# A change to a kernel

A Trainium2 kernel in raw Bass. Each change is traced through the code before it is run; then its result is given, and at the end why.

## The inputs

From the reference program:

~~~python
kernel_name = 'mk_adaln_d2_jaxref_r4_3f2461'
~~~

The reference program's inputs, by name, type and shape:

~~~text
L0_attn_query: float32 [8, 512, 256]
L0_attn_W_Q: float32 [16, 256, 1]
L0_attn_W_K: float32 [16, 256, 1]
L0_attn_W_V: float32 [16, 256, 64]
L0_attn_W_O: float32 [256, 64, 16]
L0_ffn_router_w: float32 [256, 4]
L0_ffn_router_b: float32 [4]
L0_ffn_w1: float32 [4, 256, 1024]
L0_ffn_w3: float32 [4, 256, 1024]
L0_ffn_w2: float32 [4, 1024, 256]
L0_c: float32 [8, 256]
L0_wmod: float32 [256, 1536]
L1_attn_w_qkvw: float32 [256, 1024]
L1_attn_w_out: float32 [256, 256]
L1_ffn_Wr: float32 [256, 8]
L1_ffn_br: float32 [8]
L1_ffn_W1: float32 [8, 256, 1024]
L1_ffn_W2: float32 [8, 1024, 256]
L1_c: float32 [8, 256]
L1_wmod: float32 [256, 1536]
~~~

## The kernel

This version passes the check below. Parts that the changes do not touch are left out, as marked.

~~~python
import math
import concourse.bass as bass
from concourse import mybir
fp32 = mybir.dt.float32
i32 = mybir.dt.int32
f16 = mybir.dt.float16
ALU = mybir.AluOpType
ACT = mybir.ActivationFunctionType
AX = mybir.AxisListType
B, S, D = 8, 512, 256
T = B * S
NT = T // 128
PI = math.pi
BIGW = 39680
class Sem:
    def __init__(self, sem):
        self.sem, self.n = sem, 0
    def up(self, by):
        self.n += by
        return (self, self.n)
class Queue:
    def __init__(self, name):
        self.name, self.items, self.done, self.seen = name, [], None, {}
    def wait(self, *tokens):
        most = {}
        def collect(ts):
            for t in ts:
                if isinstance(t, list):
                    collect(t)
                elif t is not None:
                    most[t[0]] = max(most.get(t[0], 0), t[1])
        collect(tokens)
        for sem, n in most.items():
            if self.seen.get(sem, 0) < n:
                self.seen[sem] = n
                self.items.append(lambda e, s=sem.sem, n=n: e.wait_ge(s, n))
    def __call__(self, f, *after, mark=True):
        self.wait(*after)
        if not mark:
            self.items.append(f)
            return None
        t = self.done.up(1)
        self.items.append(lambda e, f=f, s=t[0].sem: f(e).then_inc(s, 1))
        return t
    def dma(self, sem, out, in_, *after):
        self.wait(*after)
        t = sem.up(16)
        self.items.append(lambda e: e.dma_start(out, in_).then_inc(sem.sem, 16))
        return t
    def scatter(self, sem, out, idx, in_, *after):
        self.wait(*after)
        t = sem.up(16)
        self.items.append(lambda e: e.indirect_dma_start(
            out, bass.IndirectOffsetOnAxis(idx, 0), in_, None).then_inc(sem.sem, 16))
        return t
    def gather(self, sem, out, in_, idx, *after):
        self.wait(*after)
        t = sem.up(16)
        self.items.append(lambda e: e.indirect_dma_start(
            out, None, in_, bass.IndirectOffsetOnAxis(idx, 0)).then_inc(sem.sem, 16))
        return t
    def play(self, e):
        for f in self.items:
            f(e)
class Ring:
    def __init__(self, bufs):
        self.bufs, self.free, self.i = bufs, [[] for _ in bufs], -1
    def next(self):
        self.i = (self.i + 1) % len(self.bufs)
        free, self.free[self.i] = self.free[self.i], []
        return self.bufs[self.i], free, self.free[self.i]
def program(nc, x_in, wqk_in, wv_in, wo_in, rw_in, rb_in, w1_in, w3_in, w2_in, c0_in, m0_in,
# ... lines 73 to 75 left out
    with ctx:
        def sb(name, shape, dt=fp32):
            return ctx.enter_context(nc.sbuf_tensor(name, shape, dt))
        def sem(name):
            return Sem(ctx.enter_context(nc.semaphore(name)))
        X = sb("X", [128, NT, D])
        BIG = sb("BIG", [128, BIGW])
# ... lines 83 to 90 left out
        MOD = sb("MOD", [8, 2, 6 * D])
# ... lines 92 to 99 left out
        ps = [ctx.enter_context(nc.psum_tensor(f"ps{i}", [128, 512], fp32)) for i in range(8)]
        def dram(name, shape, dt=fp32):
            return nc.dram_tensor(name, shape, dt, kind="Internal").ap()
        def shaped(v, shape):
            if len(shape) == 1:
                return v
            names = "abcdef"[:len(shape)]
            return v.rearrange(f"p ({' '.join(names)}) -> p {' '.join(names)}",
                               **{k: s for k, s in zip(names[1:], shape[1:])})
        def view(off, *shape, dt=None, parts=128):
            n = math.prod(shape)
            words = n // 2 if dt == f16 else n
            assert off + words <= BIGW, (off, shape)
            v = BIG[0:parts, off:off + words]
            return shaped(v.bitcast(dt) if dt is not None else v, shape)
        class Area:
            def __init__(self, start):
                self.at = start
            def __call__(self, *shape, dt=None, parts=128):
                v = view(self.at, *shape, dt=dt, parts=parts)
                n = math.prod(shape)
                self.at += (n + 1) // 2 if dt == f16 else n
                return v
            def ring(self, n, *shape, dt=None):
                return Ring([self(*shape, dt=dt) for _ in range(n)])
            def pair(self, *shape):
                return self(*shape, dt=f16), self(*shape, dt=f16)
            def pairs(self, n, *shape):
                return Ring([self.pair(*shape) for _ in range(n)])
        pe, dve, act, pool, sp = (Queue(n) for n in ("pe", "dve", "act", "pool", "sp"))
        def phase_sems(n):
            for q in (pe, dve, act, pool):
                q.done = sem(f"{q.name}_{n}")
        def now(*queues):
            return [(q.done, q.done.n) for q in (queues or (pe, dve, act, pool)) if q.done.n]
        def mm(out, lhsT, rhs, start, stop, *after, mark=False):
            return pe(lambda e: e.matmul(out, lhsT, rhs, start=start, stop=stop, skip_group_check=True),
                      *after, mark=mark)
        def mm3(out, lhs, rhs, start, stop, *after, mark=False):
            mm(out, lhs[0], rhs[0], start, False, *after)
            mm(out, lhs[0], rhs[1], False, False)
            return mm(out, lhs[1], rhs[0], False, stop, mark=mark)
        def tp(out, in_, *after, mark=False, n=128):
            return pe(lambda e: e.transpose(out, in_, ident[0:n, 0:n]), *after, mark=mark)
        def tp16(out, in_, *after, mark=False):
            return pe(lambda e: e.transpose(out, in_, ident16[:, :]), *after, mark=mark)
        def copy(q, out, in_, *after):
            if q is act:
                return act(lambda e: e.activation(out, in_, ACT.Copy), *after)
            return q(lambda e: e.tensor_copy(out, in_), *after)
        def tt(q, out, a, b, op, *after):
            return q(lambda e: e.tensor_tensor(out, a, b, op), *after)
        def split(pair, src, q_lo, *after):
            h = copy(act, pair[0], src, *after)
            return [h, tt(q_lo, pair[1], src, pair[0], ALU.subtract, h)]
        def bank(i, *shape, dt=None):
            n = math.prod(shape)
            if dt == f16:
                return shaped(ps[i][:, 0:n // 2].bitcast(f16), shape)
            return shaped(ps[i][:, 0:n], shape)
        def bc(ap, axis, n):
            a = ap.unsqueeze(axis)
            shape = list(a.shape)
            shape[axis] = n
            return a.broadcast_to(shape)
        def pipeline(n, stages, begin=0, end=None):
            steps = n + len(stages) - 1
            for t in range(begin, steps if end is None else min(end, steps)):
                for s in reversed(range(len(stages))):
                    if 0 <= t - s < n:
                        stages[s](t - s)
# ... lines 171 to 176 left out
        WM = area(2, 2, 6 * D)
        CS = area(2, D, parts=8)
        cT = area(2, 2, 8)
        GT = area(2, 2, D, parts=8)
# ... lines 181 to 184 left out
        def load_x(i):
            xt.append(sp.dma(l_x[i], X[:, 8 * i:8 * i + 8, :], xv[:, 8 * i:8 * i + 8, :]))
# ... lines 187 to 200 left out
        def affine(ap, cmp, fill, base, pattern, cm, *after):
            return pool(lambda e: e.affine_select(out=ap, in_=ap, compare_op=cmp, fill=fill, base=base,
                                                  pattern=pattern, channel_multiplier=cm), *after)
        def iota(ap, pattern, base=0, cm=0, *after):
            return pool(lambda e: e.iota(ap, pattern, base=base, channel_multiplier=cm,
                                         allow_small_or_imprecise_dtypes=True), *after)
# ... lines 207 to 223 left out
        def mod_columns(l):
            pc = bank(4, 4, 8)
            for blk in range(4):
                for k in range(2):
                    t_m = mm(pc[:, blk, :], WM[:, l, k, 128 * blk:128 * blk + 128], cT[:, l, k, :],
                             k == 0, k == 1, t_cT, t_wm[l], modt, mark=(k == 1))
            yield
            a = copy(dve, modT[:, l, :, :], pc, t_m)
            modt.append(dve(lambda e: e.tensor_scalar(modT[:, l, 2:4, :], modT[:, l, 2:4, :], 1.0, None, ALU.add), a))
        def mod_rows(l, j):
            for k in range(2):
                t_m = mm(ps[1 + j][0:8, :], cT[:, l, k, :], WM[:, l, k, 512 * j:512 * j + 512],
                         k == 0, k == 1, t_cT, t_wm[l], t_row[j], mark=(k == 1))
            yield
            t_row[j] = copy(dve, MOD[:, l, 512 * j:512 * j + 512], ps[1 + j][0:8, :], t_m)
        gview = MOD.rearrange("b l (u v d) -> b l u v d", u=2, v=3)[:, :, :, 2, :]
        cview = MOD.rearrange("b l (u v d) -> b l u v d", u=2, v=3)[:, :, :, 1, :]
        def mod_gates(l):
            g = gview[:, l]
            t1 = dve(lambda e: e.tensor_scalar(GT[:, l], g, -1.0, None, ALU.mult), t_row)
            t1 = tt(dve, GT[:, l], GT[:, l], g, ALU.max, t1)
            t1 = dve(lambda e: e.tensor_scalar(GT[:, l], GT[:, l], 0.25, None, ALU.max), t1)
            t2 = dve(lambda e: e.tensor_scalar(g, g, 0.0, 2.0, ALU.is_ge, ALU.mult), t1)
            t2 = dve(lambda e: e.scalar_tensor_tensor(out=g, in0=g, scalar=-1.0, in1=GT[:, l],
                                                      op0=ALU.add, op1=ALU.mult), t2)
            t_mods.append(dve(lambda e: e.tensor_scalar(cview[:, l], cview[:, l], 1.0, None, ALU.add), t2))
        bn_last = [None] * 4
        def tile_stats(i, *ready):
            r = i % 4
            a = dve(lambda e: e.bn_stats(bnst[:, r, :], X[:, i, :]), bn_last[r], *ready)
            bn_last[r] = dve(lambda e: e.bn_aggr(stat[:, i, :], bnst[:, r, :]), a)
            return bn_last[r]
        def rstd_of(i, j, *ready):
            a = dve(lambda e: e.tensor_scalar(rstd[:, i:j], stat[:, i:j, 1], 1e-5, None, ALU.add), *ready)
            a = act(lambda e: e.activation(rstd[:, i:j], rstd[:, i:j], ACT.Sqrt), a)
            return dve(lambda e: e.reciprocal(rstd[:, i:j], rstd[:, i:j]), a)
        def xnorm(dst, i, *after):
            return dve(lambda e: e.tensor_scalar(dst, X[:, i, :], stat[:, i, 0:1], rstd[:, i:i + 1],
                                                 ALU.subtract, ALU.mult), *after)
        def settled(i, y, t_rstd, n=8):
            a = tile_stats(i, y)
            if i % n == n - 1:
                t_rstd.extend([rstd_of(i + 1 - n, i + 1, a)] * n)
# ... lines 267 to 270 left out
            def first(n):
                xn, free, users = xn_ring.next()
                got[n] = xn, xnorm(xn, tiles[n], t_stats(tiles[n]), free), users
            def second(n):
                xn, a, users = got[n]
                bk, bfree, busers = banks.next()
                for k in range(2):
                    m = tp(bk[:, k * 128:(k + 1) * 128], xn[:, k * 128:(k + 1) * 128], a, bfree, mark=(k == 1))
                users.append(m)
                got[n] = bk, m, busers
# ... lines 281 to 295 left out
            def fourth(n):
                v, a, vusers = got[n]
                hi, lo, src = place(n, v)
                got[n] = hi, lo, src, copy(act, hi, src, a), vusers
            def fifth(n):
                hi, lo, src, a, vusers = got.pop(n)
                a = tt(lo_by[l], lo, src, hi, ALU.subtract, a)
                vusers.append(a)
                ends.append(a)
            return [first, second, third, fourth, fifth]
        def gates(l, which, bk, b, *after):
            return mm(bk[:, 0:256], sel[0:8, b, :], MOD[0:8, l, (2 + 3 * which) * D:(3 + 3 * which) * D],
                      True, True, t_mods[l], t_sel, *after, mark=True)
        def slab_list(l):
            E, ins = ((4, ((w1_in, 2), (w3_in, 2), (w2_in, 8))), (8, ((v1_in, 2), (v2_in, 8))))[l]
            return [(x, n, w[x].rearrange("(k p) n -> p k n", p=128), k) for x in range(E) for n, (w, k) in enumerate(ins)]
        WD = [dram("WD0", [128, 4 * 3 * 4096], f16), dram("WD1", [128, 8 * 2 * 4096], f16)]
# ... lines 313 to 319 left out
            def load(c):
                x, n, src, k, hf = todo[c]
                st, free, users = stage.next()
                got[c] = st, sp.dma(st_sem[c % 2], shaped(st, (k // 2, 2048 // k)),
                                    src[:, hf * k // 2:(hf + 1) * k // 2, :], free), users
# ... lines 325 to 340 left out
        QC = area(NT, 32)
        QS = area(NT, 32)
        TH = area(NT, 32)
        DN = TH[:, 0:16, :].rearrange("p a b -> p (a b)").rearrange("p (t n) -> p t n", n=16)
# ... lines 345 to 348 left out
        YG = area.ring(2, D)
        GB = area(8, D)
# ... lines 351 to 353 left out
        def x_stats(i):
            a = tile_stats(i, xt[i // 8])
            if i % 4 == 3:
                ts.extend([rstd_of(i - 3, i + 1, a)] * 4)
        for i in range(8):
            x_stats(i)
        for _ in mod_columns(0):
            pass
        t_w = []
        def weight(pair, a, b):
            t_w.extend(split([w.rearrange("p a b -> p (a b)") for w in pair], wst[:, a:b], dve, t_lw))
# ... lines 365 to 368 left out
        stages = norm_T(0, lambda n, v: (hTh[:, :, n * 128:(n + 1) * 128], hTl[:, :, n * 128:(n + 1) * 128], v),
                        (xn0, vr0), tr, lambda i: ts[i], range(NT), t_hT)
        qkp = [bank(i, 16, 32) for i in (0, 5)]
        t_qks = []
        def hT_of(i, k):
            return hTh[:, k, i * 128:(i + 1) * 128], hTl[:, k, i * 128:(i + 1) * 128]
        def qk_of(i):
            for k in range(2):
                m = mm3(qkp[i // 16][:, i % 16, :], hT_of(i, k), (Wqk[0][:, k, :], Wqk[1][:, k, :]),
                        k == 0, k == 1, t_hT[i], t_w, t_cT, mark=(k == 1))
            t_qks.append(m)
        grb = Ring([ps[1], ps[2], ps[3]])
        def gate_rows(b):
            bk, bfree, busers = grb.next()
            g = gates(0, 0, bk, b, t_row, bfree)
            yield
            a = copy(dve, GB[:, b, :], bk[:, 0:256], g)
            busers.append(a)
        def later(f, *args):
            yield
            f(*args)
# ... lines 390 to 395 left out
        stages = [stages[0], idle, *stages[1:4], idle, stages[4], idle, qk_of]
# ... lines 397 to 409 left out
        KVF = area.ring(2, 2, 1024)
        KVP = area.pairs(3, 2, 1024)
        cks = view(area.at, 2, 2, NT, 16, dt=f16)
        TM = area.ring(2, 2, 1024)
        HT = area.pairs(2, 8, 128)
# ... lines 415 to 419 left out
        vr.free = [list(modt), list(t_th)]
        tr2 = tr
        t_kv0 = now(pe, dve, act, pool)
        def heads_of(ap, n=8):
            return ap.rearrange("p (h e) -> p h e", e=64)
        def l0_values(i):
# ... lines 426 to 428 left out
            for hf in range(2):
# ... lines 430 to 433 left out
                for j, q in ((0, QC), (1, QS)):
# ... lines 435 to 439 left out
                    users.extend(s_)
                    ends.extend(s_)
            return kvp, ends, pusers
        vals = [l0_values(0)]
# ... lines 444 to 461 left out
        def l0_out(i, hd, t_hd, hd_users):
            ht, hfree, husers = HT.next()
            cp = []
            for q in range(2):
# ... lines 466 to 469 left out
                hd_users.append(a)
                s_ = split([h[:, 4 * q:4 * q + 4, :] for h in ht], bk[:, :].rearrange("p (j n) -> p j n", j=4), dve, a, hfree)
                busers.extend(s_)
                cp.append(s_)
            return ht, cp, husers
        def l0_proj(i, ht, cp, husers):
            bk, bfree, busers = vr.next()
            for j in range(8):
                m = mm3(bk[:, 0:256], [h[:, j, :] for h in ht], [w[:, j, :] for w in Wo],
                        j == 0, j == 7, cp[j // 4], bfree, mark=(j == 7))
            husers.append(m)
            yg, yfree, yusers = YG.next()
            y = tt(dve, yg, bk[:, 0:256], GB[:, i // 4, :], ALU.mult, m, yfree)
            busers.append(y)
            y = tt(dve, X[:, i, :], X[:, i, :], yg, ALU.add, y)
            yusers.append(y)
            return y
        t_x = []
        late = None
        steps = converter(0, stage, halves, pool)
        for i in range(NT):
            kv, ends, kusers = vals[i]
# ... lines 492 to 500 left out
            for j, q in ((0, QC), (1, QS)):
                for hf in range(2):
                    reads.append(tt(dve, heads_of(tm[:, j, hf * 512:hf * 512 + 512]), heads_of(ps[2 * j + hf][:, :]),
                                    bc(q[:, i, 8 * hf:8 * hf + 8], 2, 64), ALU.mult, m, tfree))
            if late is not None:
                got = l0_out(*late)
            if i + 2 < NT:
# ... lines 508 to 512 left out
                        for m2 in range(2):
                            end = j == 1 and hf == 1 and m2 == 1
                            m = mm(ps[2 * j + hf][:, :], atri[:, :], kv[m2][:, j, hf * 512:hf * 512 + 512], False, True,
                                   reads, t_atri, mark=end)
            kusers.append(m)
            t_hd = tt(dve, tm[:, 0], tm[:, 0], tm[:, 1], ALU.add, reads)
            if late is not None:
                settled(late[0], l0_proj(late[0], *got), t_x)
            late = (i, tm[:, 0], t_hd, tusers)
            if 2 <= i < 2 + len(steps):
                steps[i - 2]()
        got = l0_out(*late)
        settled(late[0], l0_proj(late[0], *got), t_x)
        t_conv = [[(s_, s_.n) for s_ in sv_sem]]
        def moe(l, E, CH, w_rt, b_rt, gated, ready, t_x, t_wd, outs, beside, feed=None):
            NS = CH * NT + E - 1
            nslab = 3 if gated else 2
            span = 2 * nslab * 2048
            HB = dram(f"HB{l}", [T, 2 * D], f16)
            YT = dram(f"YT{l}", [(CH * NT + NS) * 128, D])
            area = Area(E * span // 2)
            SL = [area(NT) for c in range(CH)]
            GV = [area(NT) for c in range(CH)]
            ei = area(NS).bitcast(i32)
            gi = area(NS).bitcast(i32)
            yi = area(NS).bitcast(i32)
            base = area.at
            l_r = sem(f"l_r{l}")
            RWf = area(2, E)
            RW = area.pair(2, E)
            RB = area(E)
            sp.dma(l_r, RWf, w_rt.rearrange("(k p) n -> p k n", p=128), ready)
            t_r = sp.dma(l_r, RB, b_rt.unsqueeze(0).broadcast_to([128, E]), ready)
            t_rw = split([w.rearrange("p a b -> p (a b)") for w in RW], RWf.rearrange("p a b -> p (a b)"), dve, t_r, ready)
            LG = area(NT, E)
            HR = area.ring(4, D)
            HP = area.ring(4, 2, D, dt=f16)
            HTR = area.ring(2, 4, 128, dt=f16)
            assert not l or area.at <= 35968
            HBv = HB.rearrange("(t p) d -> p t d", p=128)
            everything = now()
            trb = Ring([ps[6], ps[7]])
            trb.free = [list(everything) for _ in range(2)]
            scb = Ring([ps[4], ps[5]])
            scb.free = [list(everything) for _ in range(2)]
            lgp = bank(0, NT, E)
            l_hb = [sem(f"l_hb{l}_{i}") for i in range(4)]
            l_ew = sem(f"l_ew{l}")
            t_ew = []
            def weights_in(i):
                if l and i >= 20:
                    i = i + 1 if i < 31 else 20
                n = E * span // 32
                t_ew.append(sp.dma(l_ew, BIG16[:, i * n:(i + 1) * n], WD[l][:, i * n:(i + 1) * n], ready, t_wd,
                                   t_feed if i == 20 else None))
            def rows_T(src, *after):
                bk, bfree, busers = trb.next()
                b16 = shaped(bk[:, 0:256].bitcast(f16), (4, 128))
                for k in range(4):
                    m = tp16(b16[:, k, :], src[:, k * 128:(k + 1) * 128], *after, bfree, mark=(k == 3))
                return b16, m, busers
            got, t_lg, t_feed = {}, [], None
            def scale_rows(b):
                sc, sfree, susers = scb.next()
                got[f"sc{b}"] = sc, susers, mm(sc[:, :], sel[0:8, b, :], MOD[0:8, l, 3 * D:5 * D], True, True,
                                               t_mods[l], t_sel, sfree, mark=True)
            def h_rows(i):
                b = i // 4
                if i % 4 == 2 and b < 7:
                    scale_rows(b + 1)
                sc, susers, t_sc = got[f"sc{b}"]
                h, hfree, husers = HR.next()
                a = dve(lambda e: e.scalar_tensor_tensor(out=h, in0=X[:, i, :], scalar=stat[:, i, 0:1], in1=sc[:, 256:512],
                                                         op0=ALU.subtract, op1=ALU.mult), t_x[i], t_sc, hfree, ready)
                a = dve(lambda e: e.scalar_tensor_tensor(out=h, in0=h, scalar=rstd[:, i:i + 1], in1=sc[:, 0:256],
                                                         op0=ALU.mult, op1=ALU.add), a)
                if i % 4 == 3:
                    susers.append(a)
                got[i] = h, a, husers
            def h_split(i):
                h, a, husers = got[i]
                hp, pfree, pusers = HP.next()
                s_ = split((hp[:, 0, :], hp[:, 1, :]), h, pool, a, pfree)
                husers.extend(s_)
                flat = hp.rearrange("p a b -> p (a b)")
                pusers.append(sp.dma(l_hb[i % 4], HBv[:, i, :], flat, s_))
                if l == 0 and i >= 22:
                    weights_in(i - 22)
                if l and i < 19:
                    weights_in(i + 12)
                got[i] = flat, s_, pusers
            def h_turn(i):
                flat, s_, pusers = got[i]
                b16, m, busers = rows_T(flat, s_)
                pusers.append(m)
                got[i] = b16, m, busers
            def h_copy(i):
                b16, m, busers = got[i]
                ht, tfree, tusers = HTR.next()
                a = copy(act, ht, b16, m, tfree)
                busers.append(a)
                got[i] = ht, a, tusers
            def logits(i):
                ht, a, tusers = got.pop(i)
                for k in range(2):
                    m = mm3(lgp[:, i, :], (ht[:, k, :], ht[:, 2 + k, :]), [w[:, k, :] for w in RW], k == 0, k == 1,
                            a, t_rw, everything, mark=(k == 1))
                tusers.append(m)
                t_lg.append(m)
            scale_rows(0)
            stages = [h_rows, lambda i: None, h_split, lambda i: None, h_turn, h_copy, logits]
            if feed:
                for t in range(12):
                    next(feed)
                    weights_in(t)
                for t in range(NT + len(stages) - 1):
                    next(feed, None)
                    pipeline(NT, stages, t, t + 1)
                t_feed = now()
            else:
                pipeline(NT, stages)
                t_feed = None
            for i in range(len(t_ew), 32):
                weights_in(i)
            m = t_lg[-1]
            t_hb = [(s_, s_.n) for s_ in l_hb]
            cur = tt(dve, LG, lgp, bc(RB, 1, NT), ALU.add, m, t_r)
            late_words = area.at
            MX, W3, PR = area(NT), area(NT, E), area(NT, E)
            AL = area(NT, E, dt=f16)
            OH = [area(NT, E) for _ in range(CH)]
            dec = area(E)
            t_io = iota(dec, [[-1, E]], E, 0, ready)
            if CH == 2:
                cur = dve(lambda e: e.tensor_reduce(MX, LG, AX.X, ALU.max), cur)
# ... lines 648 to 651 left out
                cur = tt(dve, PR, PR, bc(MX, 2, E), ALU.mult, cur)
            else:
                cur = act(lambda e: e.activation(PR, LG, ACT.Sigmoid), cur)
            for c in range(CH):
# ... lines 656 to 663 left out
            if CH == 2:
# ... lines 665 to 668 left out
                cur = tt(dve, AL, OH[0], OH[1], ALU.add, cur)
            else:
                cur = copy(dve, AL, OH[0], cur)
            rk, ct = bank(1, NT, E), bank(2, NT, E)
# ... lines 673 to 691 left out
            PS_ = area(NT, E)
# ... lines 693 to 702 left out
            if l:
                dve.wait(now(pe, act, pool), t_hb)
            cmp_ = lap(NS, E)
            cur = tt(dve, cmp_, bc(ends_, 1, NS), bc(it128, 2, E), ALU.is_le, cur, t_it)
# ... lines 707 to 711 left out
            G = 8
# ... lines 713 to 750 left out
            HIN = area.ring(3, 2 * D, dt=f16)
            HTT = area.ring(2, 4, 128, dt=f16)
            UP = area.ring(2, 1024)
            UPT = area.pairs(1 if l else 2, 8, 128)
            YO = area.ring(2, D)
# ... lines 756 to 758 left out
            for q in (act, dve, pe, pool, sp):
                q.wait(everything, t_hb)
            wide = Ring([ps[0], ps[1], ps[2], ps[3]])
            trb = Ring([ps[6], ps[7]])
# ... lines 763 to 766 left out
            def reg(j):
                def f(e):
                    regs.pop(j - 3, None)
                    regs[j] = e.value_load(ei[0:1, j:j + 1], min_val=0, max_val=(E - 1) * span)
                pe.wait(t_ei, t_ew[-1])
                pe.items.append(f)
            def mm_w(out, lhs, j, at, n, start, stop, *after, mark=False):
                for p, (m, w) in enumerate(((0, 0), (0, 1), (1, 0))):
                    r = pe(lambda e, m=m, w=w, p=p: e.matmul(
                        out, lhs[m], BIG16[:, bass.ds(regs[j] + (w * nslab * 2048 + at), n)],
                        start=start and p == 0, stop=stop and p == 2, skip_group_check=True),
                        *after, mark=mark and p == 2)
                return r
            def fetch(j):
                h, hfree, husers = HIN.next()
                return h, pool.gather(l_hi[j % 3], h, HB, gi[:, j:j + 1], t_gi, t_hb, hfree), husers
            def turn(j, h, a, husers):
                b16, m, busers = rows_T2(h, a)
                husers.append(m)
                ht, tfree, tusers = HTT.next()
                a = copy(act, ht, b16, m, tfree)
                busers.append(a)
                return ht, a, tusers
            def rows_T2(src, *after):
                bk, bfree, busers = trb.next()
                b16 = shaped(bk[:, 0:256].bitcast(f16), (4, 128))
                for k in range(4):
                    m = tp16(b16[:, k, :], src[:, k * 128:(k + 1) * 128], *after, bfree, mark=(k == 3))
                return b16, m, busers
# ... lines 796 to 812 left out
            def u_T(u, parts, uusers):
                ut, tfree, tusers = UPT.next()
                cp = []
                for q in range(2):
# ... lines 817 to 820 left out
                    uusers.append(m)
                    s_ = split([h[:, 4 * q:4 * q + 4, :] for h in ut], bk[:, :].rearrange("p (j n) -> p j n", j=4),
                               dve, m, tfree)
                    busers.extend(s_)
                    cp.append(s_)
                return ut, cp, tusers
            def down(j, ut, cp, tusers):
                bk, bfree, busers = yb.next()
                for n in range(8):
                    m = mm_w(bk[:, 0:256], [h[:, n, :] for h in ut], j, (nslab - 1) * 2048 + 256 * n, 256, n == 0, n == 7,
                             cp[n // 4], bfree, mark=(n == 7))
                tusers.append(m)
                y, yfree, yusers = YO.next()
                a = copy(act, y, bk[:, 0:256], m, yfree)
                busers.append(a)
                yusers.append(pool.scatter(l_yo[j % 2], YT, yi[:, j:j + 1], y, a, t_yi))
            fetched = [fetch(0), fetch(1)]
            turned = turn(0, *fetched[0])
            reg(0)
            late = None
            if l == 0:
                steps = converter(1, st_, hv_, pool)
            for j in range(NS):
                ht, t_ht, tusers = turned
# ... lines 845 to 858 left out
                late = (u, (p0, p1), uusers)
                if l == 0 and j % 2 == 0 and j // 2 < len(steps):
                    steps[j // 2]()
            got = u_T(*late)
# ... lines 863 to 865 left out
            YI = area.ring(3, CH, 4, D)
            l_yi = [sem(f"l_yi{l}_{i}") for i in range(3)]
            gb = Ring([ps[3], ps[4], ps[5]])
            everything = now()
            if beside:
                phase_sems(2)
                next(beside)
            YTv = YT[0:CH * T, :].rearrange("(c t p) d -> p c t d", c=CH, p=128)
            got = {}
            def rows_in(g):
                gk, gfree, gusers = gb.next()
                t_g = gates(l, 1, gk, g, gfree, everything)
                y4, yfree, yusers = YI.next()
                for c in range(CH):
                    t_y4 = sp.dma(l_yi[g % 3], y4[:, c], YTv[:, c, 4 * g:4 * g + 4, :], t_ys, yfree, everything)
                got[g] = gk, t_g, gusers, y4, t_y4, yusers
            def combine(i):
                gk, t_g, gusers, y4, t_y4, yusers = got[i // 4]
                y = y4[:, 0, i % 4, :]
                a = act(lambda e: e.activation(y, y, ACT.Copy, scale=GV[0][:, i:i + 1]), t_y4)
                if CH == 2:
                    y2 = y4[:, 1, i % 4, :]
                    a = dve(lambda e: e.scalar_tensor_tensor(
                        out=y, in0=y2, scalar=GV[1][:, i:i + 1], in1=y, op0=ALU.mult, op1=ALU.add), a)
                a = tt(dve, y, y, gk[:, 0:256], ALU.mult, a, t_g)
                if i % 4 == 3:
                    gusers.append(a)
                a = tt(pool if l == 0 or i % 2 else dve, X[:, i, :], X[:, i, :], y, ALU.add, a)
                got[i + 100] = a
                if i % 4 == 3:
                    yusers.append(a)
                if l:
                    finished(i, a)
            def stats_in(i):
                if l == 0:
                    settled(i, got.pop(i + 100), outs)
            for g in range(3):
                rows_in(g)
            for i in range(NT + 1):
                if i < NT:
                    combine(i)
                if i % 4 == 3 and i // 4 + 3 < NT // 4:
                    rows_in(i // 4 + 3)
                if i:
                    stats_in(i - 1)
                if i >= 16 and beside:
                    next(beside)
        l_o = sem("l_o")
        ov = out.rearrange("(t p) d -> p t d", p=128)
        def finished(i, a):
            if i % 4 == 3:
                sp.dma(l_o, ov[:, i - 3:i + 1, :], X[:, i - 3:i + 1, :], a)
        def attention(t_x, before, t_x2):
            area = Area(0)
            HFh, HFl = area.pair(2, 2048)
            QK = area.ring(2, 16, 256)
            PB = area.ring(3, 2, 16, 64)
            Wq, Wu = area.pair(2, 1024), area.pair(2, 256)
            xnr, vr1 = area.ring(3, D), area.ring(3, 2, 128)
            SM = area.ring(4, 2, 16)
            RS = area.ring(1, 16, 16)
            wst = PB.bufs[0].rearrange('p q k f -> p (q k f)').rearrange('p (a b) -> p a b', a=2)
            wsu = PB.bufs[1].rearrange('p q k f -> p (q k f)')[:, 0:512].rearrange('p (a b) -> p a b', a=2)
            assert area.at <= 4 * 3 * 2048
            PV = area.ring(1, 2, 1024)
            ET = area.ring(2, 16, 16, 16)
            DF = area.ring(2, 2, 16, 16)
            OB = area.ring(2, 16, 64)
            xnr2 = Ring(xnr.bufs + [view(area.at + 256 * n, D) for n in range(4)])
            vr2 = Ring(vr1.bufs + [view(area.at + 256 * n, 2, 128) for n in range(4, 11)])
            OI, OIP, OIT = area.ring(4, D), area.ring(2, 2, D, dt=f16), area.ring(2, 4, 128, dt=f16)
            YG, GS = area.ring(2, D), area.ring(2, D)
            before = now()
            l_w1 = sem("l_w1")
            sp.dma(l_w1, wst, qkvw_in.rearrange("(k p) n -> p k n", p=128), before)
            t_w1 = sp.dma(l_w1, wsu, wout_in.rearrange("(k p) n -> p k n", p=128), before)
            for q in (dve, act, pool, pe):
                q.wait(before)
            flat = "p a b -> p (a b)"
            t_wq = split([w.rearrange(flat) for w in Wq], wst.rearrange(flat), pool, t_w1)
            t_wq += split([w.rearrange(flat) for w in Wu], wsu.rearrange(flat), pool, t_w1)
            OW = dram("OW", [T * 4, 64])
            tr = Ring([ps[6], ps[7]])
            qb = Ring([ps[0], ps[1]])
            sb_ = Ring([ps[2], ps[3], ps[4]])
            eb = Ring([ps[5]])
            l_ow = [sem(f"l_ow{i}") for i in range(8)]
            def place(n, v):
                h0, b = 4 * (n // 4), n % 4
                def at(h_):
                    return h_.rearrange("p k (h b t) -> p k h b t", h=16, b=4)[:, :, h0:h0 + 4, b, :]
                return at(HFh), at(HFl), v.rearrange("p k (h t) -> p k h t", h=4)
            t_read = [None] * 16
            def norms(bh):
                ends = []
                tiles = [16 * bh + 4 * (n % 4) + n // 4 for n in range(16)]
                return ends, norm_T(1, place, ((xnr, vr1), (xnr2, vr2))[bh], tr, lambda i: t_x[i], tiles, ends)
            def project(buf, h, ci, t_h):
                qk, free, t_cp = buf
                bk, bfree, busers = qb.next()
                for k in range(2):
                    m = mm3(bk[:, 0:256], (HFh[:, k, 128 * h:128 * h + 128], HFl[:, k, 128 * h:128 * h + 128]),
                            [w[:, k, 256 * ci:256 * ci + 256] for w in Wq], k == 0, k == 1,
                            t_h, bfree, t_wq, mark=(k == 1))
                a = copy(act, qk[:, h, :], bk[:, 0:256], m, free)
                busers.append(a)
                t_cp.append(a)
                t_read[h] = m
            def scores(qk, t_cp, q2, by=(pool, pool)):
                pb, pfree, pusers = PB.next()
                ms = []
                for q in range(2):
                    ms.append(tt(by[q], pb[:, q], bc(qk[:, 2 * q2 + q, 0:64], 1, 16), qk[:, :, 64:128], ALU.mult,
                                 t_cp, pfree, t_wq))
                bk, bfree, busers = sb_.next()
                pv = pb.rearrange("p q k (f d) -> p (q k f) d", d=4)
                for d in range(4):
                    m = mm(bk[:, :], ident[:, :], pv[:, :, d], d == 0, d == 3, ms, bfree, mark=(d == 3))
                pusers.append(m)
                return bk, m, busers
            def soft(et, efree, q2, bk, m, busers):
                s4 = bk[:, :].rearrange("p (q k f) -> p q k f", q=2, k=16)
                sm, sfree, susers = SM.next()
                df, dfree, dusers = DF.next()
                a = dve(lambda e: e.tensor_reduce(sm, s4.rearrange("p q k f -> p q f k"), AX.X, ALU.max), m, sfree)
                a = tt(dve, df, s4, bc(sm, 2, 16), ALU.subtract, a, dfree)
                busers.append(a)
                susers.append(a)
                a = act(lambda e: e.activation(et[:, :, 2 * q2:2 * q2 + 2, :].rearrange("p k q f -> p q k f"), df,
                                               ACT.Exp, scale=0.5), a, efree)
                dusers.append(a)
                return a
            def values(qk, q2, ob, ofree, et, a, by=(dve, dve)):
                pv, pfree, pusers = PV.next()
                ms = []
                for q in range(2):
                    ms.append(tt(by[q], pv[:, q].rearrange("p (f d k) -> p f d k", f=16, d=4),
                                 bc(et[:, :, 2 * q2 + q, :].rearrange("p k f -> p f k"), 2, 4),
                                 qk[:, :, 128:192].rearrange("p k (f d) -> p f d k", d=4), ALU.mult, a, pfree))
                o2 = ob[:, 2 * q2:2 * q2 + 2, :]
                r = dve(lambda e: e.tensor_reduce(o2, pv.rearrange("p q (n k) -> p (q n) k", k=16), AX.X, ALU.add), ms, ofree)
                pusers.append(r)
                return r, ms
            def totals(et, a):
                bk, bfree, busers = eb.next()
                for k in range(16):
                    m = mm(bk[:, 0:256], ident[:, :], et[:, k].rearrange("p q f -> p (q f)"), k == 0, k == 15,
                           a, bfree, mark=(k == 15))
                return bk, m, busers
            def finish(c, qk, qusers, ob, ousers, r, bk, m, busers):
                bh, ci = c // 4, c % 4
                rs, rfree, rusers = RS.next()
# ... lines 1018 to 1020 left out
                rusers.append(a)
                a = tt(dve, ob, ob, qk[:, :, 192:256], ALU.mult, a)
                qusers.append(a)
                for b in range(4):
# ... lines 1025 to 1030 left out
            def rs4(ob):
                return ob.rearrange("p q (f d) -> p q f d", d=4)
# ... lines 1033 to 1035 left out
            def w_load(i):
                oi, free, users = OI.next()
                got[i] = oi, sp.dma(l_oi[i % 4], oi, OWv[i], stored[i], free), users
            def w_split(i):
                oi, a, users = got[i]
                op_, pfree, pusers = OIP.next()
                s_ = split((op_[:, 0, :], op_[:, 1, :]), oi, pool, a, pfree)
                users.extend(s_)
                got[i] = op_.rearrange("p a b -> p (a b)"), s_, pusers
            def w_turn(i):
                fl, s_, pusers = got[i]
                bk, bfree, busers = tr.next()
                b16 = shaped(bk[:, 0:256].bitcast(f16), (4, 128))
                for k in range(4):
                    m = tp16(b16[:, k, :], fl[:, k * 128:(k + 1) * 128], s_, bfree, mark=(k == 3))
                pusers.append(m)
                got[i] = b16, m, busers
            def w_copy(i):
                b16, m, busers = got[i]
                ot, tfree, tusers = OIT.next()
                a = copy(act, ot, b16, m, tfree)
                busers.append(a)
                got[i] = ot, a, tusers
            def w_product(i):
                if i % 4 == 0:
                    gk, gfree, gusers = qb.next()
                    gs, sfree, susers = GS.next()
                    a = copy(act, gs, gk[:, 0:256], gates(1, 0, gk, i // 4, gfree), sfree)
                    gusers.append(a)
                    got["g"] = gs, susers, a
                ot, a, tusers = got[i]
                bk, bfree, busers = qb.next()
                for k in range(2):
                    m = mm3(bk[:, 0:256], (ot[:, k, :], ot[:, 2 + k, :]), [w[:, k, :] for w in Wu], k == 0, k == 1,
                            a, bfree, mark=(k == 1))
                tusers.append(m)
                got[i] = bk, m, busers, got["g"]
            def w_add(i):
                bk, m, busers, (gs, susers, t_g) = got.pop(i)
                yg, yfree, yusers = YG.next()
                y = tt(dve, yg, bk[:, 0:256], gs, ALU.mult, m, yfree, t_g)
                busers.append(y)
                if i % 4 == 3:
                    susers.append(y)
                y = tt((pool, dve)[i % 2], X[:, i, :], X[:, i, :], yg, ALU.add, y)
                yusers.append(y)
                got[i] = y
            def w_settle(i):
                settled(i, got.pop(i), t_x2, 4)
            w_stages = [w_load, lambda i: None, w_split, w_turn, w_copy, w_product, w_add, w_settle]
            stored = {}
            ends, stages = norms(0)
            bufs = [(*QK.next(), )]
            bufs[0] = (bufs[0][0], bufs[0][1], [], bufs[0][2])
            stages += [lambda n: None,
                       lambda n: [project(bufs[0][:3], h, 0, ends[0:n + 1]) for h in range(n - 3, n + 1)]
                       if n % 4 == 3 else None]
            for t in range(16 + len(stages) - 1):
                yield
                pipeline(16, stages, t, t + 1)
            everything = now()
            for r in (sb_, eb):
                r.free = [list(everything) for _ in r.bufs]
            for q in (dve, act):
                q.wait(everything)
            chunk, sc, sf = {}, {}, {}
            N = 64
            def do_scores(s_):
                if s_ < N:
                    qk, free, t_cp, qusers = bufs[s_ // 8]
                    sc[s_] = scores(qk, t_cp, s_ % 8, ((dve, dve), (dve, pool), (pool, pool))[min(s_, 2)])
            def do_soft(s_):
                if s_ < N:
                    if s_ % 8 == 0:
                        chunk[s_ // 8] = ET.next()
                    et, efree, eusers = chunk[s_ // 8]
                    sf[s_] = soft(et, efree, s_ % 8, *sc.pop(s_))
            do_scores(0)
            do_scores(1)
            do_soft(0)
            pend = None
            for s_ in range(N):
                c, q2 = s_ // 8, s_ % 8
                qk, free, t_cp, qusers = bufs[c]
                et, efree, eusers = chunk[c]
                if q2 == 0:
                    ob, ofree, ousers = OB.next()
                if c == 2 and q2 == 6:
                    lo_by[1] = dve
                    ends2, stages = norms(1)
                    stages[3] = (lambda f: lambda n: (act.wait(t_read[4 * (n // 4):4 * (n // 4) + 4]), f(n)))(stages[3])
                    idle = lambda n: None
                    stages = [stages[0], idle, stages[1], idle, *stages[2:4], idle, idle, idle, stages[4]]
                def tick(n):
                    if 22 <= s_ < 32:
                        pipeline(16, stages, 4 * (s_ - 22) + n, 4 * (s_ - 22) + n + 1)
                if c < 7:
                    if q2 == 1:
                        nq, nfree, nusers = QK.next()
                        bufs.append((nq, nfree, [], nusers))
                    if c == 3:
                        heads = range(4 * (q2 - 2), 4 * (q2 - 2) + 4) if 2 <= q2 < 6 else ()
                    else:
                        heads = range(3 * (q2 - 1), 3 * (q2 - 1) + 3 + (q2 == 5)) if 1 <= q2 < 6 else ()
                do_scores(s_ + 2)
                if c < 7:
                    for h in heads:
                        project(bufs[c + 1][:3], h, (c + 1) % 4, (ends if c < 3 else ends2)[0:4 * (h // 4) + 4])
                tick(0)
                do_soft(s_ + 1)
                tick(1)
                tick(2)
                r, last = values(qk, q2, ob, ofree, et, sf[s_], (dve, pool if s_ >= 61 else dve))
                tick(3)
                if q2 == 7:
                    tot = totals(et, [sf[8 * c + n] for n in range(8)])
                    eusers.extend([*last, tot[1]])
                    pend = (c, qk, qusers, ob, ousers, r, *tot)
                if q2 == 0 and pend:
                    finish(*pend)
                    pend = None
            finish(*pend)
            everything = now()
            tr = Ring([ps[2]])
            qb = Ring([ps[1], ps[3]])
            for r in (tr, qb):
                r.free = [list(everything) for _ in r.bufs]
            yield True
            for t in range(NT + len(w_stages) - 1):
                pipeline(NT, w_stages, t, t + 1)
                yield
        t_x1 = []
        if phases >= 2:
            before = now()
            phase_sems(1)
            beside = attention(t_x1, None, t_x2 := []) if phases >= 3 else None
            moe(0, 4, 2, rw_in, rb_in, True, before, t_x, t_conv, t_x1, beside)
            t_conv = [[(s_, s_.n) for s_ in sv_sem]]
            t_x = t_x1
        if phases >= 3:
            while next(beside) is None:
                pass
            if phases == 3:
                for _ in beside:
                    pass
            t_x = t_x2
        if phases >= 4:
            before = now()
            phase_sems(3)
            moe(1, 8, 1, wr_in, br_in, False, before, t_x, t_conv, t_out := [], None, beside)
            t_x = t_out
        if phases < 4:
            for i in range(3, NT, 4):
                finished(i, now())
        sp.wait((l_o, l_o.n))
        block = ctx.enter_context(nc.Block())
        block.sync(sp.play)
        block.gpsimd(pool.play)
        block.scalar(act.play)
        block.vector(dve.play)
# ... lines 1196 to 1210 left out
def kernel(**inputs):
    import numpy as np
    import concourse.bacc as bacc
    from concourse.bass_utils import run_bass_kernel_spmd
    nc = bacc.Bacc("TRN2", target_bir_lowering=False, num_devices=1)
    arrays = {f"in_{k}": v for k, v in lay_out(inputs, np).items()}
    args = [nc.dram_tensor(k, v.shape, mybir.dt.from_np(v.dtype), kind="ExternalInput").ap() for k, v in arrays.items()]
    out = nc.dram_tensor("out_0", (T, D), fp32, kind="ExternalOutput").ap()
    program(nc, *args, out)
    r = run_bass_kernel_spmd(nc, [arrays], core_ids=[0])
    return r.results[0]["out_0"].reshape(B, S, D)
~~~

## The check

Each version is built for the chip and then run in the instruction-level simulator with its race detector on. The run must end, and the outputs must be finite and agree with the reference within bounds. A version can fail by a data race, a semaphore race, a deadlock, NaN or inf, wrong values, a read of memory that it has not written, or a refusal by the build. The simulator fills memory that was never written with NaN and refuses most reads of bytes that still belong to an earlier tile.

## Change 1, to the kernel above

~~~diff
--- before.py
+++ after.py
@@ -543,7 +543,7 @@
             RB = area(E)
             sp.dma(l_r, RWf, w_rt.rearrange("(k p) n -> p k n", p=128), ready)
             t_r = sp.dma(l_r, RB, b_rt.unsqueeze(0).broadcast_to([128, E]), ready)
-            t_rw = split([w.rearrange("p a b -> p (a b)") for w in RW], RWf.rearrange("p a b -> p (a b)"), dve, t_r, ready)
+            t_rw = []
             LG = area(NT, E)
             HR = area.ring(4, D)
             HP = area.ring(4, 2, D, dt=f16)
@@ -578,6 +578,9 @@
                                                t_mods[l], t_sel, sfree, mark=True)
             def h_rows(i):
                 b = i // 4
+                if i == 2:
+                    t_rw.extend(split([w.rearrange("p a b -> p (a b)") for w in RW],
+                                      RWf.rearrange("p a b -> p (a b)"), dve, t_r, ready))
                 if i % 4 == 2 and b < 7:
                     scale_rows(b + 1)
                 sc, susers, t_sc = got[f"sc{b}"]
@@ -910,6 +913,7 @@
                     stats_in(i - 1)
                 if i >= 16 and beside:
                     next(beside)
+                    next(beside)
         l_o = sem("l_o")
         ov = out.rearrange("(t p) d -> p t d", p=128)
         def finished(i, a):
@@ -1090,27 +1094,29 @@
             stages += [lambda n: None,
                        lambda n: [project(bufs[0][:3], h, 0, ends[0:n + 1]) for h in range(n - 3, n + 1)]
                        if n % 4 == 3 else None]
-            for t in range(16 + len(stages) - 1):
-                yield
-                pipeline(16, stages, t, t + 1)
-            everything = now()
-            for r in (sb_, eb):
-                r.free = [list(everything) for _ in r.bufs]
-            for q in (dve, act):
-                q.wait(everything)
             chunk, sc, sf = {}, {}, {}
             N = 64
             def do_scores(s_):
                 if s_ < N:
                     qk, free, t_cp, qusers = bufs[s_ // 8]
-                    sc[s_] = scores(qk, t_cp, s_ % 8, ((dve, dve), (dve, pool), (pool, pool))[min(s_, 2)])
+                    sc[s_] = scores(qk, t_cp, s_ % 8, (dve if s_ == 1 else pool, pool))
             def do_soft(s_):
                 if s_ < N:
                     if s_ % 8 == 0:
                         chunk[s_ // 8] = ET.next()
                     et, efree, eusers = chunk[s_ // 8]
                     sf[s_] = soft(et, efree, s_ % 8, *sc.pop(s_))
-            do_scores(0)
+            for t in range(35):
+                yield
+                pipeline(16, stages, t, t + 1)
+                if t == 16 + len(stages):
+                    do_scores(0)
+            everything = now()
+            for r in (sb_, eb):
+                for n in range(r is sb_, len(r.bufs)):
+                    r.free[n].extend(everything)
+            for q in (dve, act):
+                q.wait(everything)
             do_scores(1)
             do_soft(0)
             pend = None
~~~

### Trace

**Step 1. The diff, hunk by hunk.**
- `t_rw` becomes an empty list. The `split` of `RWf` into `RW` (one act copy, one dve subtract) leaves the head of `moe`, ahead of `everything = now()`.
- `h_rows` at `i == 2` emits that split. It touches `RWf`, `RW`, act, dve and `l_r`.
- The combine loop calls `next(beside)` twice for `i >= 16`.
- `attention`: the prologue loop becomes `range(35)`. `do_scores(0)` moves into it (`PB` slot 0, ps[2]). The `everything` tokens are now added only to `sb_` slots 1 and 2 and to `eb` slot 0. Score products 0 and 1 change engine.

**Step 2. Is `t_rw` filled before its reader?** `logits` is stage 6, so `logits(0)` is emitted at t=6. `h_rows(2)` is emitted at t=2. The list is read when `mm3(..., a, t_rw, everything, ...)` is called, so it then holds two tokens. The act copy waits on `t_r` and `ready`, and the subtract waits on the copy. In the fed call the twelve early `next(feed)` calls run attention's w stages. For l=1, `RWf` starts at 32768+64+117 = 32949. The w buffers (`OI` onward) begin at 4096+8192+6144+2048+512+768+768+128+256+2048+8192+1024+2048 = 36224, and `assert not l or area.at <= 35968` keeps the moe area below them. `RW` is not overwritten. This closes.

**Step 3. What does `everything` hold after the move?** `now` returns `[(q.done, q.done.n) for q in ... if q.done.n]`. Directly before `moe(0, ...)` stands `phase_sems(1)`, which gives pe, dve, act and pool new `Sem` objects with n=0. `attention(...)` is a generator, so calling it emits nothing. Inside `moe`, ahead of `everything = now()`, the printed code now emits only the two `sp.dma` calls, and those count on `l_r`. All four counts are 0, so `everything == []`.

Previously the split stood there, giving act n=1 and dve n=1. Its act copy waited on `ready`, the end of phase 0 on pe, dve, act and pool. A wait on those tokens therefore implied that phase 0 had ended on these four queues.

**Step 4. Which users of `everything` lose an order?** In the printed lines, `trb.free`, `scb.free` and the argument in `logits` do.
- `trb` (ps[6], ps[7]): `h_turn(0)` waits on `s_`, made from `h`, whose first dve instruction waits on `ready`. The order is recovered transitively.
- `lgp` (bank 0): it waits on `a`, from `h_copy`, behind the same chain. It is safe.
- `scb` (ps[4], ps[5]): `scale_rows(0)` emits `mm(sc[:, :], sel..., MOD..., True, True, t_mods[l], t_sel, sfree)`, with `sfree` now empty. `t_mods[0]` and `t_sel` are setup tokens of phase 0. There is no `ready` in this call. It is the first PE instruction of moe 0.
- `scale_rows(1)`, from `h_rows(2)` at t=2, takes ps[5], again with empty `sfree`. No PE instruction comes between the two, since `h_turn(0)` is emitted at t=4.

So PE writes both ps[4] and ps[5] with no wait on the end of phase 0.

**Step 5. Who last used those banks?** The last work of phase 0 is `l0_proj` for tile 31. Its eight `mm3` groups go into `vr.next()`, and `y = tt(dve, yg, bk[:, 0:256], GB..., ALU.mult, m, yfree)` reads that bank on dve. The line that builds `vr` is left out. Printed evidence is `vr.free = [list(modt), list(t_th)]`: two slots, one guarded by `modt`, the reader of `bank(4, 4, 8)`, and one by `t_th`, while `qkp` is banks 0 and 5. The main loop uses `ps[2 * j + hf]`, banks 0 to 3. That leaves ps[4] and ps[5] for `vr`.

**Step 6. Does anything order that dve read ahead of the PE write?** Suppose tile 31 used ps[4]. PE issues `m`, then `scale_rows(0)` into ps[4]. Dve waits on `m` and then reads. PE has no wait on dve's later count, so the pair is unordered.

Suppose tile 31 used ps[5]. Tile 30's read of ps[4] is then covered, because PE waited on `cp[...]` of tile 31, whose dve subtract follows that read in dve's queue. But `scale_rows(1)` writes ps[5] directly behind `scale_rows(0)`, with nothing ordering tile 31's read. Either parity leaves one unordered pair, so the hidden count of `vr.next()` calls in `l0_values` does not matter.

The Trainium skill's page "PSUM — Partial Sum Buffer" says that TensorE writing and VectorE reading the same bank and quadrant at once is a collision, which the hardware does not arbitrate. PE's in-order matmuls do not order dve's read ahead of PE's write here. This is a real write-after-read hazard, in both timing and order. A [128,512] write follows the group at once, while dve must still see the semaphore and read 256 columns.

**Step 7. The double `next(beside)`.** One call follows `phase_sems(2)`, and i = 16..32 gives 17×2 = 34 more. That reaches the 35th yield, t=34. `stages` has 5+2 = 7 entries, so work ends at t=21. At t=23 `do_scores(0)` runs, after `project` for n=15 at t=21. At i=16 `stats_in(15)` precedes both calls, so `t_x1` holds 16 tokens, and tiles 0..15 are all that `norms(0)` needs. The following `while next(beside) is None` runs to `yield True`. The counts agree.

**Step 8. Early `do_scores(0)`.** It uses ps[2]. The combine's `gb` uses ps[3..5], and ps[2]'s moe users are covered by `q.wait(before)` on pe. `PB` slot 0 was `wst`; its readers are in `t_wq`, which the pool products wait on. `range(r is sb_, ...)` starts at 1 for `sb_`, so slot 0 keeps its own `busers` list, which `soft` fills. Slots 1, 2 and `eb` receive `everything`, covering the gate banks. Step 0 uses `(pool, pool)`, and both operands lie in SBUF. Nothing fails here.

**Step 9. Weighing.** The scheduling change in attention holds together. The moved split silently empties `everything` in moe 0, which was the only thing ordering one of the two `scale_rows` matmuls behind phase 0's last dve read of the same bank. Wrong values could follow, but the race detector would meet the unordered PSUM accesses first. The one reservation is the unprinted `vr` ring line. The forecast is a data race on ps[4] or ps[5] at the start of the first moe.

Verdict before the run: it fails with a data race (chance of passing: 6 in 100).

### Result

The version failed with a data race.

~~~text
PsumBankConflict: PSUM bank conflict (core 0): DVE READ(ps5) and the earlier PE WRITE(ps5) both use PSUM bank 5, partitions 0-31, and nothing orders them: the earlier instruction is PE instruction #2254 and engine DVE is only synchronized with PE instructions through #2252.
Prior Instruction I-12397 :  PE Matmult out=[dt.float32@ps5_set:[[512, 128], [1, 512]]] in=[dt.float32@MOD_set+768:[[3072, 8], [1, 512]], dt.float32@sel_set+128:[[1024, 8], [1, 128]]] start_tensor_calc=True stop_tensor_calc=True tile_size=(32, 128) tile_position=(0, 0)  update:S[pe_1]++1
Current Instruction I-7071 : DVE TensorTensor wait:S[pe_0]>=308 out=[dt.float32@BIG_set+19776:[[39680, 128], [1, 256]]] in=[dt.float32@ps5_set:[[512, 128], [1, 256]], dt.float32@BIG_set+21824:[[39680, 128], [1, 256]]] op=AluOpType.mult  update:S[dve_0]++1
~~~

## Trying a fix

Step 6 found this, in its second parity: PE #2254, with `sel_set+128` and update `pe_1`, is `scale_rows(1)` on ps5; DVE I-7071 is the gate multiply of `l0_proj`. `everything` needs `ready`. Moe 1 has the same empty list after `phase_sems(3)`, so the shared line serves both.

~~~diff
--- before.py
+++ after.py
@@ -551,5 +551,5 @@
             assert not l or area.at <= 35968
             HBv = HB.rearrange("(t p) d -> p t d", p=128)
-            everything = now()
+            everything = now() + ready
             trb = Ring([ps[6], ps[7]])
             trb.free = [list(everything) for _ in range(2)]
~~~

`scale_rows(0)` and `scale_rows(1)` now wait on all four counts of the earlier phase, so its last DVE reads of ps[4] and ps[5] come first. The tokens in `ready` were all emitted before `moe`, so no wait cycle arises, and both callers pass a list. The moved split stays at `h_rows(2)`. The remaining risk is a fault in the early `do_scores(0)` or in left-out lines that the first failure hid; the counted yields and banks speak against it. Chance of passing: 88 in 100.

The patched version passed the check.

The run confirms the cure for the checker; the patched version was not run on a chip. `ready` restores PE's wait on the earlier phase and adds no order beyond it, since the `trb` and `lgp` users already follow `ready` through their operands. No hunk of the change is given up: the split stays in `h_rows`. The shared line also fills the empty list of moe 1. No run tested whether moe 1 races without it, so an empty list there is not by itself shown to be a fault.

## Why change 1 failed

The rule that decides the case is that a snapshot taken just after a counter reset is empty, and an empty list orders nothing. Before the change, the `RW` split's tokens in `everything` carried the end of the earlier phase, because its act copy waited on `ready`. The Trainium skill's "PSUM — Partial Sum Buffer" says that TensorE writing and VectorE reading one bank and quadrant together raises `PSUM_COLLISION`, with no arbitration and wrong data in the read. On a chip the read can return wrong data; how often was not measured.

The trace in hindsight. Steps 3, 4 and 6 decided it. Step 5 inferred ps[4] and ps[5] for `vr` from printed evidence, its ring line being left out; the message confirms ps5, and the pair is step 6's second case.

Step 1's "Score products 0 and 1 change engine" holds only for the two products of `do_scores(0)`, which go from `(dve, dve)` to `(pool, pool)`; `do_scores(1)` keeps `(dve, pool)`.

Step 8 is false in "covered by `q.wait(before)` on pe": inside `attention`, `before = now()` first runs right after `phase_sems(2)`, so it is empty. The order on ps[2] comes from `rows_in`, whose `gates(l, 1, gk, g, gfree, everything)` makes PE wait on tokens taken before that reset.

The patched version's pass settles the doubled `next(beside)` and the early `do_scores(0)` for the checker only.

To carry over. When an instruction moves past a snapshot such as `everything = now()` that follows a counter reset, recompute the snapshot. If the moved instruction's wait was what carried the earlier phase into it, check the first use of each buffer or PSUM bank that relied on the snapshot against that phase's last use of it. A user that reaches the earlier phase's end through its operands, as `h_turn` does here, needs no more.
